# A change to a kernel

A Trainium2 kernel in raw Bass. Each change is traced through the code before it is run; then its result is given, and at the end why.

## The inputs

From the reference program:

~~~python
kernel_name = 'mk_xattn_ffn_d2_seqx_r4_8ca3ec'
~~~

The reference program's inputs, by name, type and shape:

~~~text
x: float32 [64, 128, 256]
ctx_1024: float32 [64, 128, 256]
L0_xattn_Wq: float32 [256, 256]
L0_xattn_bq: float32 [256]
L0_xattn_Wk: float32 [256, 256]
L0_xattn_bk: float32 [256]
L0_xattn_Wv: float32 [256, 256]
L0_xattn_bv: float32 [256]
L0_xattn_Wo: float32 [256, 256]
L0_xattn_bo: float32 [256]
L0_ffn_ln1_w: float32 [256]
L0_ffn_ln1_b: float32 [256]
L0_ffn_ln2_w: float32 [256]
L0_ffn_ln2_b: float32 [256]
L0_ffn_smha_sim: float32 [256, 8]
L0_ffn_smha_gates: float32 [8]
L0_ffn_q_proj: float32 [8, 256, 128]
L0_ffn_k_proj: float32 [8, 256, 128]
L0_ffn_v_proj: float32 [8, 256, 128]
L0_ffn_o_proj: float32 [8, 128, 256]
L0_ffn_moe_sim: float32 [256, 8]
L0_ffn_moe_gates: float32 [8]
L0_ffn_w1: float32 [8, 256, 256]
L0_ffn_w2: float32 [8, 256, 256]
L1_xattn_Wq: float32 [256, 256]
L1_xattn_bq: float32 [256]
L1_xattn_Wk: float32 [256, 256]
L1_xattn_bk: float32 [256]
L1_xattn_Wv: float32 [256, 256]
L1_xattn_bv: float32 [256]
L1_xattn_Wo: float32 [256, 256]
L1_xattn_bo: float32 [256]
L1_ffn_router_w: float32 [8, 256]
L1_ffn_router_b: float32 [8]
L1_ffn_expert_w: float32 [8, 256, 256]
L1_ffn_expert_b: float32 [8, 256]
~~~

## The kernel

This version passes the check below. Parts that the changes do not touch are left out, as marked.

~~~python
from collections import namedtuple
from contextlib import ExitStack
import numpy as np
import concourse.bass as bass
from concourse import mybir
F32 = mybir.dt.float32
F32R = mybir.dt.float32r
BF16 = mybir.dt.bfloat16
U32 = mybir.dt.uint32
I32 = mybir.dt.int32
ALU = mybir.AluOpType
ACT = mybir.ActivationFunctionType
AX = mybir.AxisListType
P = 128
C = 256
KT = C // P
H = 16
D = C // H
E = 8
HID = 128
UH = 4
UNITS = H // UH
LN_EPS = 1e-5
HIDDEN = 1e30
CHUNK = 8
# ... lines 26 to 31 stand in the diff
    return namedtuple("named", values)(*values.values())
def wait(eng, sem, value):
    if isinstance(value, int) and value <= 0:
        return
    eng.wait_ge(sem, value)
def is_(index, value):
    return isinstance(index, int) and index == value
def mm3(pe, out, left, right, first, last):
    pe.matmul(out, left[0], right[0], start=first, stop=False)
    pe.matmul(out, left[1], right[0], start=False, stop=False)
    return pe.matmul(out, left[0], right[1], start=False, stop=last)
class Signals:
    def __init__(self, nc, before=None):
        self.nc, self.before = nc, before
        self.stack, self.all = ExitStack(), []
    def sem(self, name):
        self.all.append(self.stack.enter_context(self.nc.semaphore(name)))
        return self.all[-1]
    def clear_before(self, sp):
        if self.before is not None:
            for sem in self.before.all:
                sp.sem_clear(sem)
# ... lines 54 to 69 stand in the diff
            bits = np.array([rest], np.float32).view(np.uint32) & np.uint32(0xFFFF0000)
            out.append(np.float64(bits.view(np.float32)[0]))
            rest = rest - out[-1]
        return out
    count_q, count_k = np.zeros((P, P)), np.zeros((P, P))
    for j in range(UNITS):
        half, quarter = k % 2 == j // 2, k % 4 == j
        more = 1.5 if j % 2 == j // 2 else 2.0
        for r, (mine, times) in enumerate(((half, 2.0), (quarter, more))):
# ... lines 79 to 96 stand in the diff
        "token": np.arange(N_SEQ)[None, :] * P + k[:, None],
        "tiles": np.tile(np.arange(N_SEQ + E), (P, 1)),
        "rank": np.tile(np.arange(E, 0, -1), (P, 2, 1)),
        "minus_half": np.full((P, 2), -0.5),
        "one": np.ones((P, 1)),
        "euler": np.full((P, 2, E), np.e),
    }
ROWS = [("L0_ffn_smha_gates", E), ("L0_ffn_moe_gates", E), ("L1_ffn_router_b", E)] + [
    (f"{L}_xattn_{n}", C) for L in ("L0", "L1") for n in ("bv", "bo")] + [
    (f"L0_ffn_{n}", C) for n in ("ln1_w", "ln1_b", "ln2_w", "ln2_b")]
FIRST_ROWS = 3 * E + 2 * C
COLUMNS = [(f"{L}_xattn_{n}", 1) for L in ("L0", "L1") for n in ("bq", "bk")] + [
    ("L0_ffn_smha_sim", E), ("L0_ffn_moe_sim", E), ("L1_ffn_router_w", E)]
def layouts(a):
    on_partitions = lambda w: w.reshape(KT, P, -1).transpose(1, 0, 2).reshape(P, -1)
    def score_order(w):
        return w.reshape(-1, UNITS, 2, 2, D).transpose(0, 2, 1, 3, 4).reshape(w.shape)
    def value_order(w):
        return w.reshape(-1, 2, 2, UH, D).transpose(0, 2, 1, 3, 4).reshape(w.shape)
    def output_order(w):
        return w.reshape(KT, 2, UH, D, C).transpose(0, 2, 1, 3, 4).reshape(C, C)
    def attention_weights(wq, wk, wv, wo):
        return np.concatenate([on_partitions(w) for w in (score_order(wq), score_order(wk), value_order(wv),
# ... lines 120 to 128 left out
    qkv = np.concatenate([a[f"L0_ffn_{n}_proj"] for n in "qkv"], 2)
    columns = {**a, "L1_ffn_router_w": a["L1_ffn_router_w"].T}
    expert_b = a["L1_ffn_expert_b"].reshape(E * C)
    return {
        "x": a["x"], "ctx": ctx,
        "constants": np.concatenate([c.reshape(P, -1).astype(np.float32) for c in constants().values()], 1),
        "rows": np.concatenate([a[n] for n, _ in ROWS]),
        "columns": np.concatenate([on_partitions(columns[n]) for n, _ in COLUMNS], 1),
        "expert_b": expert_b,
        "weights0": attention_weights(*(w.T for w in L0)),
        "weights1": np.concatenate([on_partitions(w) for w in qkv] + [w for w in a["L0_ffn_o_proj"]], 1),
        "weights2": np.concatenate([on_partitions(w) for n in ("w1", "w2") for w in a[f"L0_ffn_{n}"]], 1),
        "weights3": attention_weights(*L1),
        "weights4": np.concatenate([on_partitions(w.T) for w in a["L1_ffn_expert_w"]], 1),
    }
def busy(pe, S, bank, count):
    for _ in range(count):
        pe.matmul(S.bank[bank], S.before16, S.before16.unsqueeze(1).broadcast_to([P, 4, P]), start=True, stop=True)
# ... lines 147 to 183 left out
    sb = lambda name, shape, dt=F32: mem.enter_context(nc.sbuf_tensor(f"route_{name}", shape, dt))
# ... lines 185 to 196 left out
        last = pe.matmul(route_banks(S)[3], X.ones[:], R.raw[:, k, :], start=k == 0, stop=k == KT - 1)
# ... lines 198 to 209 left out
        last = pe.matmul(route_banks(S)[1][p % 2], R.raw[:, k, :], X.xT[:, p % 2, k, :], start=k == 0, stop=k == KT - 1)
# ... lines 211 to 216 left out
        last = pe.transpose(route_banks(S)[2][p // GROUP % 2][:, 2 * (p % GROUP) + s, :],
                            X.dotsT[:, p % 2, s * P:(s + 1) * P], S.ident[0:E, 0:E])
# ... lines 219 to 227 left out
def keep_sums(dve, S, X):
    dve.wait_ge(X.sums_made, 1)
    dve.tensor_copy(X.column_sums[:], route_banks(S)[3]).then_inc(X.sums_kept, 1)
    dve.wait_ge(X.sums_kept, 1)
def describe(dve, S, X, at):
    dve.scalar_tensor_tensor(S.rows[:, at, C], S.mean[:, at], -1.0, S.rstd[:, at], ALU.mult, ALU.mult).then_inc(X.meta, 1)
    dve.tensor_copy(S.rows[:, at, C + 1], S.rstd[:, at]).then_inc(X.meta, 1)
    dve.tensor_copy(S.rows[:, at, C + 3].bitcast(U32), S.token[:, at]).then_inc(X.meta, 1)
def offsets(dve, S, R, X, g):
    size = [P, 2 * GROUP, E]
    shift = S.rows[:, 2 * GROUP * g:2 * GROUP * (g + 1), C].unsqueeze(2).broadcast_to(size)
    over = lambda t: t.unsqueeze(1).broadcast_to(size)
    dve.wait_ge(X.meta, 3 if g < S.n_seq // (2 * GROUP) - 1 else 6)
    dve.tensor_tensor(X.offset[:], over(X.column_sums[:]), shift, ALU.mult).then_inc(X.offset_step, 1)
    dve.wait_ge(X.offset_step, 2 * g + 1)
    dve.tensor_tensor(X.offset[:], X.offset[:], over(R.bias[:]), ALU.add).then_inc(X.offset_step, 1)
    dve.wait_ge(X.offset_step, 2 * g + 2)
def attention(nc, S, L, ctx_dram, W, bias, counted, load_next, signals, first, next_norms, next_table, x_dram=None, R=None, X=None):
    NP = S.n_seq // 2
    early, late = slice(0, S.n_seq - 4), slice(S.n_seq - 2, S.n_seq)
# ... lines 248 to 254 stand in the diff
        sem = lambda name: signals.sem(f"{L}_{name}")
        normed = sb("normed", [P, 2, C])
        ctx_in = sb("ctx_in", [P, 2, KT * 2 * P])
        nT = [sb("nT_hi", [P, KT, 2 * P], F32R), sb("nT_lo", [P, KT, 2 * P], F32R)]
        cT = [sb("cT_hi", [P, 2, KT, 2 * P], F32R), sb("cT_lo", [P, 2, KT, 2 * P], F32R)]
# ... lines 260 to 266 stand in the diff
        sums, recip = sb("sums", [P, 2, KT, UH, 2]), sb("recip", [P, 2, KT, UH * 2])
        recip_wide = sb("recip_wide", [P, 2, KT, UH * 2 * D])
        o_raw, o_sb = sb("o_raw", [P, 2, 2, KT * P]), sb("o", [P, KT * P])
        oT = [sb("oT_hi", [P, 2, KT, P], F32R), sb("oT_lo", [P, 2, KT, P], F32R)]
        score_bank = [S.bank[u].rearrange("p (h k) -> p h k", h=UH) for u in range(UNITS)]
        pT_ps = [S.bank[n].rearrange("p (h k) -> p h k", h=UH) for n in (4, 0, 4, 4)]
        o_ps = S.bank[5].rearrange("p (z m q) -> p z m q", z=2, m=KT)
        nT_ps, k_ps = (S.bank[6].rearrange("p (k t) -> p k t", k=KT) for _ in range(2))
        v_ps = S.bank[6].rearrange("p (s c) -> p s c", s=2)
        q_ps = S.bank[7].rearrange("p (k t) -> p k t", k=KT)
        y_ps = S.bank[7].rearrange("p (s c) -> p s c", s=2)
        ctx_loaded = [sem("ctx_even_loaded"), sem("ctx_odd_loaded")]
        n_ready, bo_added, x_done = sem("n_ready"), sem("bo_added"), sem("x_done")
        tn_ready, nhi_ready, nlo_ready = sem("tn_ready"), sem("nhi_ready"), sem("nlo_ready")
        chi_ready, clo_ready = sem("chi_ready"), sem("clo_ready")
        q_made, k_made, v_made, y_made = sem("q_made"), sem("k_made"), sem("v_made"), sem("y_made")
        q_ready, kT_ready, v_ready, v_cleared = sem("q_ready"), sem("kT_ready"), sem("v_ready"), sem("v_cleared")
        halves_ready = sem("halves_ready")
        scores_ready, max_ready, exp_done = sem("scores_ready"), sem("max_ready"), sem("exp_done")
        pT_made, pT_ready, pv_done, o_kept = sem("pT_made"), sem("pT_ready"), sem("pv_done"), sem("o_kept")
        recip_done, recip_spread, recip_turned = sem("recip_done"), sem("recip_spread"), sem("recip_turned")
# ... lines 288 to 294 left out
        def pairs(eng, step, unrolled=False):
# ... lines 296 to 307 left out
        with nc.Block() as block:
# ... lines 309 to 339 left out
            def _(pe):
# ... lines 341 to 356 left out
                def project_v(p, b):
                    pe.wait_ge(kT_ready, p + 1)
                    for s in range(2):
                        for k in range(KT):
                            last = mm3(pe, v_ps[:, s, :], [t[:, b, k, s * P:(s + 1) * P] for t in cT],
                                       [w[:, 2, k, :] for w in (W.hi, W.lo)], k == 0, k == KT - 1)
                    last.then_inc(v_made, 1)
                def project_q(p, m):
                    if m == 0:
                        pe.wait_ge(nlo_ready, p + 1)
                        wait(pe, x_done, p - 2)
                    for k in range(KT):
                        last = mm3(pe, q_ps[:, m, :], [w[:, 0, k, m * P:(m + 1) * P] for w in (W.hi, W.lo)],
                                   [t[:, k, :] for t in nT], k == 0, k == KT - 1)
                    last.then_inc(q_made, 1)
                def project_o(p, s):
                    if s == 0:
                        pe.wait_ge(o_ready, 2 * p + 2)
                        if is_(p, NP - 1) or is_(p, NP - 2):
                            pe.wait_ge(x_done, p)
                        else:
                            pe.wait_ge(q_ready, p + 3)
                    for k in range(KT):
                        last = mm3(pe, y_ps[:, s, :], [t[:, s, k, :] for t in oT],
# ... lines 381 to 395 stand in the diff
                    for i in range(UH):
                        m, e = divmod(i, 2)
                        for u in range(UNITS):
                            at = slice(32 * u, 32 * u + 32)
                            last = pe.matmul(score_bank[u][:, i, :], q_half[at, e, m, s * P:(s + 1) * P],
                                             kT[at, b, m, s * P:(s + 1) * P], start=False, stop=True,
                                             skip_group_check=True)
                    last.then_inc(scores_ready, 1)
                def turn_p(p, k):
                    wait(pe, exp_done, UP * p + k + 1)
                    if k % UNITS != 1:
                        wait(pe, pT_ready, UP * p + k - (k % UNITS == 2))
                    for i in range(UH):
                        last = pe.transpose(pT_ps[k % UNITS][:, i, :], probs[:, k % UNITS, i, :], S.ident[:])
                    last.then_inc(pT_made, 1)
                def times_v(p, b, k):
                    s, u = divmod(k, UNITS)
                    m, e = divmod(u, 2)
                    wait(pe, pT_ready, UP * p + k + 1)
                    if u == 0:
                        wait(pe, o_kept, 2 * p + s)
# ... lines 417 to 423 stand in the diff
                    pe.wait_ge(recip_spread, 2 * p + s + 1)
                    for m in range(KT):
                        last = pe.transpose(o_ps[:, 1, m, :], recip_wide[:, s, m, :], S.ident[:])
                    last.then_inc(recip_turned, 1)
                def step(p, b):
                    for s in range(2):
                        before = (p, b, UNITS) if s else (p - 1, 1 - b, UP)
                        exists = s == 1 or not is_(p, 0)
                        score(p, b, s)
                        if exists:
                            turn_p(before[0], before[2] - 1)
                        if s == 0 and more(p, 1):
                            project_v(p + 1, 1 - b)
                        if s == 1 and more(p, 2):
                            project_k(p + 2, b)
                        if exists:
                            for u in range(UNITS, 0, -1):
                                times_v(before[0], before[1], before[2] - u)
                        turn_p(p, UNITS * s)
                        if exists:
                            turn_recip(before[0], before[2] // UNITS - 1)
                        for half in range(2):
                            if s == 0 and more(p, 1):
                                project_q(p + 1, half)
                            if s == 1 and not is_(p, 0):
                                project_o(p - 1, half)
# ... lines 450 to 464 left out
                pairs(pe, step)
                turn_p(NP - 1, UP - 1)
# ... lines 467 to 469 left out
                for u in range(UNITS, 0, -1):
                    times_v(NP - 1, 1, UP - u)
# ... lines 472 to 489 left out
            def _(act):
                def norm(p):
                    wait(act, tn_ready, p)
                    for s in range(2):
                        n = 2 * p + s
                        last = act.activation(normed[:, s, :], S.x[:, n, :], ACT.Identity, bias=S.shift[:, bass.ds(n, 1)],
                                              scale=S.rstd[:, bass.ds(n, 1)])
                    last.then_inc(n_ready, 1)
                def keep_k(p, b):
                    act.wait_ge(k_made, p + 1)
                    wait(act, scores_ready, 2 * (p - 1))
                    for m in range(KT):
                        last = act.activation(kT[:, b, m, :], k_ps[:, m, :], ACT.Identity, bias=bias.k[:, m:m + 1])
                    last.then_inc(kT_ready, 1)
                def round_n(p):
                    act.wait_ge(tn_ready, p + 1)
                    wait(act, q_made, 2 * p)
                    act.activation(nT[0][:], nT_ps, ACT.Copy).then_inc(nhi_ready, 1)
                def round_c(p, b):
                    act.wait_ge(ctx_loaded[b], 8 * (p - b) + 16)
                    wait(act, v_made, p - 1)
                    act.activation(cT[0][:, b].rearrange("p k t -> p (k t)"), ctx_in[:, b], ACT.Copy
                                   ).then_inc(chi_ready, 1)
                def keep_q(p):
                    act.wait_ge(q_made, 2 * p + 2)
                    wait(act, halves_ready, p)
                    for m in range(KT):
                        last = act.activation(q_sb[:, m, :], q_ps[:, m, :], ACT.Identity, bias=bias.q[:, m:m + 1])
# ... lines 518 to 528 stand in the diff
                    last.then_inc(exp_done, 1)
                def step(p, b):
                    if more(p, 2):
                        round_c(p + 2, b)
                    for u in range(UNITS):
                        exps(p, u)
                    if more(p, 1):
                        keep_q(p + 1)
                    if more(p, 2):
                        round_n(p + 2)
                    for u in range(UNITS):
                        exps(p, UNITS + u)
                    if more(p, 2):
                        keep_k(p + 2, b)
                    if more(p, 3):
                        if first and is_(p, 1):
                            act.wait_ge(late_ready, 1)
                        if is_(p, HEAD - 1 if first else NP - 4):
                            act.wait_ge(late_ready, 2 if first else 1)
                        norm(p + 3)
                def round_w(n):
# ... lines 550 to 567 left out
                pairs(act, step, True)
                if not first:
                    act.activation(S.warm[:], S.one, ACT.Sqrt)
                    keep_x(act, S, X, 0)
                    keep_x(act, S, X, 1)
                    keep_dots(act, S, X, 0)
                    keep_x(act, S, X, 2)
                    keep_dots(act, S, X, 1)
                for n in range(next_norms):
                    act.wait_ge(next_step, (VAR_STEPS, SECOND_STEPS)[n])
                    act.activation(S.root[:, early], S.var[:, early], ACT.Sqrt).then_inc(next_root, 1)
                if not first:
                    keep_x(act, S, X, 3)
                    keep_dots(act, S, X, 2)
                    keep_dots(act, S, X, 3)
                act.activation(S.warm[:], S.one, next_table)
            @block.vector
            def _(dve):
                def rest_n(p):
                    dve.wait_ge(nhi_ready, p + 1)
                    dve.tensor_tensor(nT[1][:], nT_ps, nT[0][:].bitcast(F32), ALU.subtract).then_inc(nlo_ready, 1)
# ... lines 589 to 606 stand in the diff
                    dve.tensor_copy(probsT[:, k % UNITS], pT_ps[k % UNITS]).then_inc(pT_ready, 1)
                def invert(p, s):
                    dve.wait_ge(exp_done, UP * p + (s + 1) * UNITS)
                    wait(dve, recip_spread, 2 * p + s - 1)
                    dve.reciprocal(recip[:, s], sums[:, s].rearrange("p m h e -> p m (h e)")).then_inc(recip_done, 1)
                def keep_o(p, s):
                    n = 2 * p + s
                    dve.wait_ge(pv_done, UP * p + (s + 1) * UNITS)
                    dve.wait_ge(recip_turned, n + 1)
                    wait(dve, o_done, n - 1)
                    dve.tensor_copy(o_raw[:, s].rearrange("p z c -> p (z c)"), S.bank[5]).then_inc(o_kept, 1)
                def residual(p):
                    dve.wait_ge(y_made, 2 * p + 2)
                    dve.wait_ge(bo_added, p + 1)
                    two = S.x[:, bass.ds(2 * p, 2), :]
                    dve.tensor_tensor(two, y_ps, two, ALU.add).then_inc(x_done, 1)
                def stats(p):
                    dve.wait_ge(x_done, p + 1)
                    for s in range(2):
                        n = 2 * p + s
                        last = dve.bn_stats(S.stats[:, n, :], S.x[:, n, :])
                    last.then_inc(stats_done, 1)
                def step(p, b):
                    for s in range(2):
                        before = (p, 0) if s else (p - 1, 1)
                        exists = s == 1 or not is_(p, 0)
                        row_max(p, UNITS * s)
                        if exists:
                            keep_p(before[0], UNITS * before[1] + UNITS - 1)
# ... lines 636 to 638 left out
                        if exists:
                            keep_o(*before)
# ... lines 641 to 680 left out
                if not first:
                    dve.memset(v_pad[:], 0.0).then_inc(v_cleared, 1)
# ... lines 683 to 706 left out
                pairs(dve, step, True)
                chain = Norm(dve, next_step)
                keep_p(NP - 1, UP - 1)
# ... lines 710 to 734 left out
            def _(pool):
# ... lines 736 to 739 left out
                def split_q(p):
# ... lines 741 to 743 left out
                    for e in range(2):
                        last = pool.tensor_tensor(q_half[:, e].rearrange("p k t -> p (k t)"), flat,
                                                  S.head_half[:, e:e + 1].broadcast_to([P, KT * 2 * P]), ALU.mult)
                    last.then_inc(halves_ready, 1)
                def add_bo(p):
                    pool.wait_ge(n_ready, p + 1)
                    for s in range(2):
                        n = 2 * p + s
                        last = pool.tensor_tensor(S.x[:, n, :], S.x[:, n, :], bias.o[:], ALU.add)
                    last.then_inc(bo_added, 1)
                def spread(p, s):
                    pool.wait_ge(recip_done, 2 * p + s + 1)
                    wait(pool, recip_turned, 2 * p + s - 1)
                    narrow = recip[:, s].rearrange("p m g -> p (m g)").unsqueeze(2).broadcast_to([P, KT * 2 * UH, D])
                    pool.tensor_tensor(recip_wide[:, s].rearrange("p m (g d) -> p (m g) d", d=D), narrow,
                                       S.one.unsqueeze(2).broadcast_to([P, KT * 2 * UH, D]), ALU.mult).then_inc(recip_spread, 1)
# ... lines 760 to 784 left out
                def root(at, n):
                    pool.wait_ge(late_step, VAR_STEPS * n)
                    pool.tensor_tensor(S.rstd[:, at], S.var[:, at], S.minus_half[:, 0:1].broadcast_to([P, at.stop - at.start]),
                                       ALU.pow).then_inc(late_root, 1)
                if first:
                    pool.memset(v_pad[:], 0.0).then_inc(v_cleared, 1)
# ... lines 791 to 795 left out
                pairs(pool, step, True)
# ... lines 797 to 801 left out
def normalize_gate(dve, chain, G):
# ... lines 803 to 805 left out
    then(dve.tensor_tensor(G.sim[:], G.sim[:], G.norm[:].unsqueeze(1).broadcast_to([P, KT, E]), ALU.mult))
# ... lines 807 to 812 left out
def gate_tiles(sb, n, summed):
    more = 0 if summed else 1
    count = {"summed": summed, "logit_made": 1 + more, "half": 5 + more, "steps": 10 + more}
# ... lines 816 to 821 left out
        last = pe.matmul(out[:, 0:E], left[1][k], columns[:, k, 0:E], start=False, stop=k == KT - 1)
# ... lines 823 to 846 left out
        last = dve.max(T.best[:, i, :], T.logit[:, i, :])
# ... lines 848 to 856 left out
        last = dve.max(T.order[:, i, :], T.key[:, i, :])
    then(last)
def gate_after(dve, T, out, exp_done, step, index, ready):
    then = gate_chain(dve, T, step, index, T.half)
# ... lines 861 to 863 left out
        last = ts(T.active[:, i, :], T.key[:, i, :], T.order[:, i, 1:2], T.none[:, i:i + 1], ALU.is_ge, ALU.mult)
    then(last)
    then(dve.scalar_tensor_tensor(T.active[:], T.logit[:], 0.0, T.active[:], ALU.is_gt, ALU.add))
    dve.wait_ge(exp_done, index + 1)
    then(dve.scalar_tensor_tensor(T.exp[:], T.exp[:], 1.0, T.active[:], ALU.max, ALU.mult))
    then(dve.tensor_reduce(T.total[:], T.exp[:], AX.X, ALU.add))
    then(dve.reciprocal(T.total[:], T.total[:]))
    for i in each:
        last = ts(out[:, i, :], T.exp[:, i, :], T.total[:, i:i + 1], None, ALU.mult)
    last.then_inc(ready, 1)
def parities(eng, count, step, ahead=2, begin=0, unrolled=False):
    if unrolled:
        for n in range(begin, count):
            step(n, n % 2)
        return
    for n in range(begin, ahead):
# ... lines 880 to 886 left out
def mixture_attention(nc, S, L, W, G, ln_w, ln_b, next_ln, hs_dram, load_next, signals):
    NS = S.n_seq
    late, early = slice(NS - 4, NS), slice(0, NS - 2)
    Q3 = 3 * HID
    ORDER = (3, 0, 1, 2, 5, 4, 7, 6)
    with ExitStack() as mem:
        def sb(name, shape, dt=F32):
            return mem.enter_context(nc.sbuf_tensor(f"{L}_{name}", shape, dt))
# ... lines 895 to 905 left out
        neg_max, row_sum, row_scale = sb("neg_max", [P, 1]), sb("row_sum", [P, 1]), sb("row_scale", [P, 1])
# ... lines 907 to 918 left out
        names = ("n_made scaled n_ready squared guarded rooted tn_ready nhi_ready nlo_ready first_made first_read "
                 "gate_step gate_exp gate_ready kept q_even_made q_odd_made even_added odd_read odd_added "
                 "turned qkT_ready scored max_ready exp_done recip_done pT_made pT_ready attn_made "
# ... lines 922 to 936 left out
        with nc.Block() as block:
# ... lines 938 to 960 left out
            def _(pe):
# ... lines 962 to 990 left out
                def score(s):
                    pe.wait_ge(M.qkT_ready, s + 1)
                    wait(pe, M.pT_ready, s)
                    pe.matmul(scores, qkT[:, 0, :], qkT[:, 1, :], start=True, stop=True).then_inc(M.scored, 1)
                def turn_p(s):
                    pe.wait_ge(M.exp_done, s + 1)
                    wait(pe, M.pT_ready, s)
                    pe.transpose(pT_ps, probs[:], S.ident[:]).then_inc(M.pT_made, 1)
                def times_v(s, b):
                    pe.wait_ge(M.pT_ready, s + 1)
# ... lines 1001 to 1050 left out
            def _(act):
                def norm(s, b):
                    wait(act, M.tn_ready, s - 1)
                    act.activation(normed[:, b, :], S.x[:, s, :], ACT.Identity, bias=S.shift2[:, bass.ds(s, 1)],
                                   scale=S.rstd2[:, bass.ds(s, 1)]).then_inc(M.n_made, 1)
                def first_ln(s):
                    wait(act, M.o_even_added, 4 * (s - 1) + 1)
                    act.activation(y[:], S.x[:, s, :], ACT.Identity, bias=S.shift[:, bass.ds(s, 1)],
# ... lines 1059 to 1087 left out
                def exps(s):
                    act.wait_ge(M.max_ready, s + 1)
                    wait(act, M.pT_made, s)
                    wait(act, M.recip_done, s)
                    act.activation(probs[:], masked[:], ACT.Exp, bias=neg_max[:], scale=-1.0, accum_out=row_sum[:]).then_inc(M.exp_done, 1)
                def keep_p(s):
                    act.wait_ge(M.pT_made, s + 1)
                    wait(act, M.attn_made, s)
                    act.activation(probsT[:], pT_ps, ACT.Copy).then_inc(M.pT_ready, 1)
# ... lines 1097 to 1175 left out
            def _(dve):
# ... lines 1177 to 1183 left out
                def gate_first(s):
                    dve.wait_ge(M.first_made, s + 1)
                    dve.wait_ge(M.rooted, s + 1)
                    gate_before(S, dve, T, G, dots_ps.unsqueeze(1), M.gate_step, s)
# ... lines 1188 to 1204 left out
                def row_max(s):
                    dve.wait_ge(M.scored, s + 1)
                    wait(dve, M.exp_done, s)
                    dve.memset(S.carrier[:, 0:1], 0.0)
                    dve.tensor_tensor_reduce(masked[:], scores, S.hidden[:], 1.0, LARGEST, ALU.add, ALU.min, neg_max[:]
                                             ).then_inc(M.max_ready, 1)
                def sum_scale(s):
                    dve.wait_ge(M.exp_done, s + 1)
# ... lines 1213 to 1281 left out
                def affine_next():
                    w, b = (t[:].unsqueeze(1).broadcast_to([P, 2, C]) for t in next_ln)
# ... lines 1284 to 1341 left out
            def _(pool):
# ... lines 1343 to 1374 left out
                def step(s, b):
# ... lines 1376 to 1390 left out
                    halves = S.minus_half[:, 0:1].broadcast_to([P, 4])
# ... lines 1392 to 1417 left out
def mixture_mlp(nc, S, L, W, G, ln_w, ln_b, hs_dram, load_next, signals):
    NS = S.n_seq
    NP = NS // 2
    late = slice(NS - 2, NS)
    early = slice(0, NS - 2)
    with ExitStack() as mem:
        def sb(name, shape, dt=F32):
            return mem.enter_context(nc.sbuf_tensor(f"{L}_{name}", shape, dt))
# ... lines 1426 to 1456 left out
        with nc.Block() as block:
            @block.sync
            def _(sp):
# ... lines 1460 to 1470 left out
                parities(sp, NP, step, 4, begin=4)
# ... lines 1472 to 1701 left out
            def _(pool):
# ... lines 1703 to 1709 left out
                def affine(p):
                    pool.wait_ge(M.n_made, p)
                    wide = lambda t: t[:].unsqueeze(1).broadcast_to([P, 2, C])
# ... lines 1713 to 1734 left out
def routed_experts(nc, S, L, W, R, X, bias_dram, out_dram, signals):
    NP = S.n_seq // 2
    early, late = slice(0, S.n_seq - 4), slice(S.n_seq - 4, S.n_seq)
# ... lines 1738 to 1746 left out
    with ExitStack() as mem:
        def sb(name, shape, dt=F32):
            return mem.enter_context(nc.sbuf_tensor(f"{L}_{name}", shape, dt))
# ... lines 1750 to 1766 left out
        bias = sb("bias", [P, E, C], F32R)
# ... lines 1768 to 1777 left out
        names = ("set bias_loaded bias_rounded bias_split whi_ready wlo_ready shifted logit_step gate_step logits_ready exp_done "
# ... lines 1779 to 1784 left out
        with nc.Block() as block:
# ... lines 1786 to 1807 left out
            def _(pe):
                def places(g):
# ... lines 1810 to 1812 left out
                    pe.matmul(flat(place_ps[g % 2]), S.before16, flat(chosen[:, g]), start=True, stop=True)
                    for s in range(GS - 1):
                        rest = GS - 1 - s
                        last = pe.matmul(place_ps[g % 2][:, s + 1:, :], X.ones16[:],
                                         chosen[:, g, s, :].unsqueeze(1).broadcast_to([P, rest, E]),
                                         start=False, stop=True, skip_group_check=True)
                    if g:
                        pe.wait_ge(M.so_far_ready, g)
                        last = pe.matmul(place_ps[g % 2], X.ones16[:],
                                         so_far16[:, g - 1, :].unsqueeze(1).broadcast_to([P, GS, E]),
                                         start=False, stop=True, skip_group_check=True)
# ... lines 1824 to 1828 left out
                for p in range(GROUP, NP):
# ... lines 1830 to 1834 left out
                    if p == GROUP + 1:
                        places(0)
                    if p >= 2 * GROUP and p % GROUP == 2:
                        places(p // GROUP - 1)
                turn_logits(NP - 1)
                places(NG - 1)
# ... lines 1841 to 1848 left out
                def load_experts(n):
                    at = slice(LOADED * n, LOADED * (n + 1))
                    return nc.values_load_multi_w_load_instructions(
                        expert_at[0:1, at], [pe.engine], min_val=0, max_val=E - 1,
                        skip_runtime_bounds_check_because="the table's entries end in a minimum with E - 1")[1]
                def times_w(t, e):
                    pick = lambda w, k: w[:, k, bass.ds(e, 1), :].rearrange("p e c -> p (e c)")
                    wait(pe, M.y_ready, t - NT + 1)
                    pe.matmul(y_ps[t % NT], minus_two[:], bias[:, bass.ds(e, 1), :].rearrange("p e c -> p (e c)"),
# ... lines 1858 to 1879 left out
            def _(act):
# ... lines 1881 to 1883 left out
                for p in range(GROUP, NP):
# ... lines 1885 to 1887 left out
                    if p == GROUP + 1 or p > 2 * GROUP and p % GROUP == 2:
                        act.wait_ge(M.logits_ready, p // GROUP)
                        act.activation(exp[:], logit[:], ACT.Exp).then_inc(M.exp_done, 1)
# ... lines 1891 to 1893 left out
                act.activation(exp[:], logit[:], ACT.Exp).then_inc(M.exp_done, 1)
# ... lines 1895 to 1898 left out
                def norm_m(t):
# ... lines 1900 to 1902 left out
                    act.activation(m_normed[:, t % NT, :], tile[:, b, 0:C], ACT.Identity, bias=tile[:, b, C:C + 1],
# ... lines 1904 to 1915 left out
            def _(dve):
                tt = dve.tensor_tensor
                wide = lambda t: t[:].unsqueeze(2).broadcast_to([P, GS, E])
                over = lambda t: t.unsqueeze(1).broadcast_to([P, GS, E])
# ... lines 1920 to 1926 left out
                def choose(g):
                    at = slice(GS * g, GS * (g + 1))
                    by_token = lambda t: t.unsqueeze(2).broadcast_to([P, GS, E])
# ... lines 1930 to 1936 left out
                    then(dve.tensor_reduce(top[:], logit[:], AX.X, ALU.max))
# ... lines 1938 to 1940 left out
                    then(dve.tensor_reduce(order[:], tied[:], AX.X, ALU.max))
                    tt(chosen[:, g], over(S.rank[:, 0, :]), wide(order), ALU.is_equal).then_inc(M.chosen_ready, 1)
                    dve.wait_ge(M.chosen_ready, g + 1)
                    then(dve.tensor_reduce(mine[:, g, :], chosen[:, g].rearrange("p s e -> p e s"), AX.X, ALU.add))
# ... lines 1945 to 1949 left out
                def weigh(g):
                    then = chain(M.weighed, 3 * g)
                    dve.wait_ge(M.exp_done, g + 1)
                    then(dve.tensor_reduce(total[:], exp[:], AX.X, ALU.add))
                    then(dve.reciprocal(weight[:, g, :], total[:]))
                    then(dve.tensor_copy(S.rows[:, GS * g:GS * (g + 1), C + 2], weight[:, g, :]))
                def address(g):
# ... lines 1957 to 1960 left out
                    then(dve.tensor_reduce(slot[:], place[:], AX.X, ALU.add))
                    dve.tensor_copy(slots[:, GS * g:GS * (g + 1)], slot[:]).then_inc(M.slots_ready, 1)
                def table():
                    then = chain(M.table_step, 0)
                    c0, c1, c2, c3 = (sums[:, n, :] for n in range(4))
                    new = slice(E, 2 * E)
                    dve.wait_ge(M.count_made, 1)
                    then(dve.tensor_copy(count[:], count_ps[0:1, :]))
                    then(tt(many[:], count[:].unsqueeze(2).broadcast_to([1, E, TOKENS // P]),
                            S.token[0:1, :].unsqueeze(1).broadcast_to([1, E, TOKENS // P]), ALU.is_gt))
                    then(dve.tensor_reduce(c0[:, new], many[:], AX.X, ALU.add))
# ... lines 1972 to 1974 left out
                    by_tile = lambda t: t.unsqueeze(1).broadcast_to([1, TILES, E])
                    then(tt(passed[:], S.tiles[0:1, :].unsqueeze(2).broadcast_to([1, TILES, E]), by_tile(c3[:, new]), ALU.is_ge))
                    then(tt(passed_tiles[:], passed[:], by_tile(c0[:, new]), ALU.mult))
                    then(dve.tensor_reduce(expert[:], passed[:], AX.X, ALU.add))
                    then(dve.tensor_reduce(begun[:], passed_tiles[:], AX.X, ALU.add))
# ... lines 1980 to 1999 left out
                def split_bias():
                    dve.wait_ge(M.bias_loaded, 16)
                    dve.scalar_tensor_tensor(minus_two[:], S.ident[:, 0:1].broadcast_to([P, P]), -1.0,
                                             S.ident[:, 1:2].broadcast_to([P, P]), ALU.mult, ALU.subtract).then_inc(M.bias_rounded, 1)
                    dve.tensor_copy(bias_hi, bias_row).then_inc(M.bias_rounded, 1)
                    dve.wait_ge(M.bias_rounded, 2)
                    dve.scalar_tensor_tensor(bias[:].rearrange("p e c -> p (e c)"), bias_hi.bitcast(F32), S.ident[:, 1:2],
# ... lines 2007 to 2038 left out
            def _(pool):
                pool.wait_ge(late_step, VAR_STEPS)
                pool.tensor_tensor(S.rstd[:, late], S.var[:, late], S.minus_half[:, 0:1].broadcast_to([P, 4]), ALU.pow
                                   ).then_inc(late_root, 1)
                pool.wait_ge(X.meta, 3)
                for s in range(S.n_seq):
# ... lines 2045 to 2049 left out
                    pool.indirect_dma_start(sorted_rows, bass.IndirectOffsetOnAxis(slots[:, s:s + 1], 0),
                                            S.rows[:, s, :], None).then_inc(M.scattered_most if s == S.n_seq - 5 else M.scattered, 16)
# ... lines 2052 to 2057 left out
def load_x(dma, S, a, n):
    at = slice(n * CHUNK, (n + 1) * CHUNK)
    dma.dma_start(S.x[:, at, :], a["x"][at].rearrange("s t c -> t s c")).then_inc(S.x_loaded[n], 16)
def x_stats(dve, S, n, begin, count):
    dve.wait_ge(S.x_loaded[n], 16)
    for s in range(n * CHUNK + begin, n * CHUNK + begin + count):
        last = dve.bn_stats(S.stats[:, s, :], S.x[:, s, :])
    last.then_inc(S.x_measured, 1)
def setup(nc, S, a, gates, R):
    loaded, columns_loaded, gates_loaded = S.sem("setup_loaded"), S.sem("columns_loaded"), S.sem("gates_loaded")
    S.weights_loaded, S.rows_loaded = S.sem("weights0_loaded"), S.sem("rows_loaded")
    S.x_loaded = [S.sem(f"x{n}_loaded") for n in range(S.n_seq // CHUNK)]
    S.x_measured = S.sem("x_measured")
    first = slice(0, CHUNK)
    step, worked, squared, made, rooted = (S.sem(f"setup_{n}") for n in ("step", "worked", "squared", "made", "rooted"))
    chunk_step, chunk_root, gate_step = S.sem("chunk_step"), S.sem("chunk_root"), S.sem("gates_step")
    rows = lambda begin, end: (S.row_tile[:, begin:end], a["rows"][begin:end].partition_broadcast(P))
    S.load_rows = lambda dma: dma.dma_start(*rows(FIRST_ROWS, sum(w for _, w in ROWS))).then_inc(S.rows_loaded, 16)
# ... lines 2076 to 2083 left out
    S.finish_gates = finish_gates
    with nc.sbuf_tensor("setup_ones", [P, P], F32) as ones, nc.Block() as block:
        @block.sync
        def _(sp):
            sp.dma_start(S.columns[:], a["columns"]).then_inc(columns_loaded, 16)
            sp.dma_start(*rows(0, 3 * E)).then_inc(gates_loaded, 16)
# ... lines 2090 to 2094 left out
        def _(act):
            act.dma_start(S.raw[:, 0:4 * KT * C], a["weights0"]).then_inc(S.weights_loaded, 16)
            act.dma_start(*rows(3 * E, FIRST_ROWS)).then_inc(loaded, 16)
            for n, G in enumerate(gates):
# ... lines 2099 to 2104 left out
        def _(pe):
            for n, G in enumerate(gates):
# ... lines 2107 to 2110 left out
        def _(dve):
# ... lines 2112 to 2116 left out
            for n, G in enumerate(gates):
                measure_gate(dve, chain, G, S.bank[n], squared, n)
            for begin in (0, 4):
                x_stats(dve, S, 0, begin, 4)
# ... lines 2121 to 2126 left out
        def _(pool):
            pool.wait_ge(loaded, 2 * 16)
            pool.wait_ge(chunk_step, VAR_STEPS)
            pool.tensor_tensor(S.rstd[:, first], S.var[:, first], S.minus_half[:, 0:1].broadcast_to([P, CHUNK]), ALU.pow
                               ).then_inc(chunk_root, 1)
def program(nc, a, out):
    with ExitStack() as mem:
        def sb(name, shape, dt=F32):
            return mem.enter_context(nc.sbuf_tensor(name, shape, dt))
        S = Named()
        S.n_seq = a["x"].shape[0]
        S.sem = lambda name: mem.enter_context(nc.semaphore(name))
        S.bank = [mem.enter_context(nc.psum_tensor(f"bank{n}", [P, 512], F32))[:] for n in range(8)]
        S.rows = sb("x_all", [P, S.n_seq, ROW])
        S.x = S.rows[:, :, 0:C]
        S.stats = sb("stats", [P, S.n_seq, 6])
        S.mean, S.var, S.root = (sb(n, [P, S.n_seq]) for n in ("mean", "var", "root"))
        S.rstd, S.rstd2 = sb("rstd", [P, S.n_seq]), sb("rstd2", [P, S.n_seq])
        S.shift, S.shift2 = S.var, S.root
        S.raw = sb("raw_weights", [P, 2 * E * KT * C])
        S.ffn_normed = sb("ffn_normed", [P, 2, C])
        S.carrier, S.warm = sb("carrier", [P, 2]), sb("warm", [P, 1])
        def parts(tile, widths):
            ends = np.cumsum(widths)
            return [tile[:, int(e) - w:int(e)] for e, w in zip(ends, widths)]
        shapes = {n: c.shape[1:] for n, c in constants().items()}
        widths = [int(np.prod(s)) for s in shapes.values()]
        S.constants = sb("constants", [P, sum(widths)])
# ... lines 2155 to 2162 stand in the diff
        row = dict(zip([n for n, _ in ROWS], parts(S.row_tile, [w for _, w in ROWS])))
        S.columns = sb("columns", [P, KT * sum(w for _, w in COLUMNS)])
        column = dict(zip([n for n, _ in COLUMNS], parts(S.columns, [KT * w for _, w in COLUMNS])))
        by_expert = lambda name: column[name].rearrange("p (k e) -> p k e", k=KT)
        def gate(name, split):
            return named(sim=by_expert(f"{name}_sim"), work=sb(f"{name}_work", [P, KT, E]), norm=sb(f"{name}_norm", [P, E]),
                         split=sb(f"{name}_split", [P, KT, 2 * E], F32R)[:] if split else None, gates=row[f"{name}_gates"])
        B = {L: named(q=column[f"{L}_bq"], k=column[f"{L}_bk"], v=row[f"{L}_bv"], o=row[f"{L}_bo"])
             for L in ("L0_xattn", "L1_xattn")}
        ln1, ln2 = ((row[f"L0_ffn_{n}_w"], row[f"L0_ffn_{n}_b"]) for n in ("ln1", "ln2"))
        attention_gate, mlp_gate = gate("L0_ffn_smha", False), gate("L0_ffn_moe", True)
        R = named(raw=by_expert("L1_ffn_router_w"), split=sb("router_split", [P, KT, 2 * E], F32R)[:],
                  bias=row["L1_ffn_router_b"])
        hs_dram = nc.dram_tensor("hs", a["x"].shape, F32).ap()
        def weights(own, name, shape):
            return [own.enter_context(nc.sbuf_tensor(f"{name}_{part}", shape, F32R)) for part in ("hi", "lo")]
        weights_loaded = [S.sem(f"weights{n}_loaded") for n in range(1, 5)]
        def load_weights(n):
            def start(dma):
                source = a[f"weights{n}"]
                dma.dma_start(S.raw[:, 0:source.shape[1]], source).then_inc(weights_loaded[n - 1], 16)
# ... lines 2184 to 2191 left out
        with ExitStack() as own:
# ... lines 2193 to 2195 left out
            ends = np.cumsum([KT * (Q3 + (E if e == 1 else 0)) for e in range(E)])
            W.hi, W.lo = ([t[:, int(end) - KT * width:int(end)].rearrange("p (k w) -> p k w", k=KT)
                           for end, width in zip(ends, [Q3 + (E if e == 1 else 0) for e in range(E)])] for t in flat)
# ... lines 2199 to 2205 left out
            before, signals = signals, Signals(nc, signals)
            mixture_attention(nc, S, "M1", W, attention_gate, *ln1, ln2, hs_dram, load_weights(2), signals)
            before.stack.close()
        with ExitStack() as own:
# ... lines 2210 to 2213 left out
            before, signals = signals, Signals(nc, signals)
            mixture_mlp(nc, S, "M2", W, mlp_gate, *ln2, hs_dram, load_weights(3), signals)
            before.stack.close()
        X = routing(nc, mem, S.sem)
        with ExitStack() as own:
            W = Named()
            W.hi, W.lo = weights(own, "W3", [P, 4, KT, C])
            before, signals = signals, Signals(nc, signals)
            attention(nc, S, "L1", a["ctx"], W, B["L1_xattn"], False, load_weights(4), signals, False, 1, ACT.Exp, R=R, X=X)
            before.stack.close()
        with ExitStack() as own:
# ... lines 2225 to 2227 left out
            before, signals = signals, Signals(nc, signals)
            routed_experts(nc, S, "M4", W, R, X, a["expert_b"], out, signals)
            before.stack.close()
            signals.stack.close()
def kernel(**inputs):
# ... lines 2233 to 2236 left out
    for name, value in layouts({n: np.asarray(v) for n, v in inputs.items()}).items():
        value = np.ascontiguousarray(value)
# ... lines 2239 to 2243 left out
~~~

## The check

Each version is built for the chip and then run in the instruction-level simulator with its race detector on. The run must end, and the outputs must be finite and agree with the reference within bounds. A version can fail by a data race, a semaphore race, a deadlock, NaN or inf, wrong values, a read of memory that it has not written, or a refusal by the build. The simulator fills memory that was never written with NaN and refuses most reads of bytes that still belong to an earlier tile.

## Change 1, to the kernel above

~~~diff
--- before.py
+++ after.py
@@ -26,6 +26,8 @@
 ROW = C + 4
 N_SEQ = 64
 LARGEST = 3e38
+FULL_GROUPS = 32 - 6
+LATE = 3 * FULL_GROUPS
 class Named:
     pass
 def named(**values):
@@ -54,16 +56,14 @@
 def constants():
     k = np.arange(P)
     causal = k[:, None] <= k[None, :]
-    pairs, triples = 2 * 32 - 6 - 12, 12
-    of_three = (2.0 ** np.array([75, 24, -27]), np.array([0.0, 2.0 ** -51, 1.0]), 2.0 ** 51)
-    of_two = (2.0 ** np.array([63, -20]), np.array([0.0, 2.0 ** -20]), 2.0 ** 63)
-    hide_q, hide_k, begin = np.zeros((2, P, P)), np.zeros((2, P, P)), 0
-    for n, (rows, keys, later) in enumerate([of_three] * triples + [of_two] * pairs):
-        end = begin + len(rows)
+    rows, keys, later = 2.0 ** np.array([75, 24, -27]), np.array([0.0, 2.0 ** -51, 1.0]), 2.0 ** 51
+    hide_q, hide_k = np.zeros((2, P, P)), np.zeros((2, P, P))
+    for n, begin in enumerate(range(0, P, 3)):
+        end = min(begin + 3, P)
         for u in range(UNITS):
-            at = (n // 32, 32 * u + (n if n < 32 else n - 32 + 6))
-            hide_q[at][begin:end], hide_k[at][begin:end], hide_k[at][end:] = rows, keys, later
-        begin = end
+            at = (0, 32 * u + 6 + n) if n < FULL_GROUPS else (1, 32 * u + n - FULL_GROUPS)
+            hide_q[at][begin:end], hide_k[at][begin:end] = rows[:end - begin], keys[:end - begin]
+            hide_k[at][end:] = later
     def thirds(v):
         out, rest = [], np.float64(v)
         for _ in range(3):
@@ -79,18 +79,17 @@
             for n, part in enumerate(thirds(-np.log(times))):
                 count_q[32 * j + 3 * r + n] = mine
                 count_k[32 * j + 3 * r + n] = mine * part
-    counted = (k % 32 < 6)[:, None]
     def packed(v):
         bits = v.astype(np.float32).view(np.uint32) >> np.uint32(16)
         return np.ascontiguousarray(bits.astype(np.uint16)).view(np.float32)
     return {
         "ident": np.eye(P),
         "hidden": np.where(causal.T, 0.0, HIDDEN),
-        "hide_q": packed(hide_q[0]),
-        "hide_k": packed(hide_k[0]),
-        "rest_q": packed(np.where(counted, count_q, hide_q[1])),
-        "rest_k": packed(hide_k[1]),
-        "rest_count_k": packed(np.where(counted, count_k, hide_k[1])),
+        "mask_q": packed(hide_q[0] + count_q),
+        "mask_k": packed(hide_k[0]),
+        "mask_count_k": packed(hide_k[0] + count_k),
+        "late_q": packed(hide_q[1]),
+        "late_k": packed(hide_k[1]),
         "head_half": (k[:, None] // D % 2 == np.arange(2)[None, :]) * -D ** -0.5,
         "before": packed(1.0 * (k[:, None] < k[None, :])),
         "region": np.tile(np.arange(E) * (N_SEQ * P + P), (P, 1)),
@@ -248,7 +247,7 @@
     HEAD = 10 if first else 2
     second, third = slice(CHUNK, 3 * CHUNK), slice(3 * CHUNK, S.n_seq)
     UP = 2 * UNITS
-    rest_k16 = S.rest_count_k16 if counted else S.rest_k16
+    mask_k16 = S.mask_count_k16 if counted else S.mask_k16
     with ExitStack() as mem:
         def sb(name, shape, dt=F32):
             return mem.enter_context(nc.sbuf_tensor(f"{L}_{name}", shape, dt))
@@ -260,7 +259,7 @@
         q_sb = sb("q", [P, KT, 2 * P])
         q_half = sb("q_half", [P, 2, KT, 2 * P])
         kT = sb("kT", [P, 2, KT, 2 * P])
-        v_pad = sb("v_pad", [P, 2, 2, 2, 2 * UH, 32])
+        v_pad = sb("v_pad", [P, 2, 2, H * 2 * D + 2 * D])
         probs = sb("probs", [P, UNITS, UH, P])
         probsT = sb("probsT", [P, UNITS, UH, P])
         neg_max = sb("neg_max", [P, UNITS, UH])
@@ -381,15 +380,18 @@
                                    [w[:, 3, k, :] for w in (W.hi, W.lo)], k == 0, k == KT - 1)
                     last.then_inc(y_made, 1)
                 def score(p, b, s):
-                    for q16, k16, start in ((S.hide_q16, S.hide_k16, True), (S.rest_q16, rest_k16, False)):
-                        for u in range(UNITS):
-                            at = slice(32 * u, 32 * u + 32)
-                            if start:
-                                wait(pe, exp_done, UP * p + UNITS * (s - 1) + u + 1)
-                            if start and u == 0:
-                                wait(pe, pT_ready, UP * p + UNITS * (s - 1) + 2)
-                            pe.matmul(score_bank[u], q16[at, :], k16[at, :].unsqueeze(1).broadcast_to([32, UH, P]),
-                                      start=start, stop=True, skip_group_check=not start)
+                    for u in range(UNITS):
+                        at = slice(32 * u, 32 * u + 32)
+                        wait(pe, exp_done, UP * p + UNITS * (s - 1) + u + 1)
+                        if u == 0:
+                            wait(pe, pT_ready, UP * p + UNITS * (s - 1) + 2)
+                        pe.matmul(score_bank[u], S.mask_q16[at, :], mask_k16[at, :].unsqueeze(1).broadcast_to([32, UH, P]),
+                                  start=True, stop=True)
+                    for u in range(UNITS):
+                        at = slice(32 * u, 32 * u + 32)
+                        pe.matmul(score_bank[u][:, :, LATE:], S.late_q16[at, :],
+                                  S.late_k16[at, LATE:].unsqueeze(1).broadcast_to([32, UH, P - LATE]),
+                                  start=False, stop=True, skip_group_check=True)
                     if s == 0:
                         pe.wait_ge(halves_ready, p + 1)
                         pe.wait_ge(kT_ready, p + 1)
@@ -417,7 +419,7 @@
                     if k == 0:
                         pe.wait_ge(v_ready, p + 1)
                     for i in range(UH):
-                        last = pe.matmul(o_ps[32 * i:32 * (i + 1), 0, m, :], v_pad[:, b, s, e, UH * m + i, :],
+                        last = pe.matmul(o_ps[32 * i:32 * (i + 1), 0, m, :], v_pad[:, b, s, 32 * (2 * UH * e + UH * m + i):32 * (2 * UH * e + UH * m + i + 1)],
                                          probsT[:, u, i, :], start=u == 0, stop=True, skip_group_check=True)
                     last.then_inc(pv_done, 1)
                 def turn_recip(p, s):
@@ -518,11 +520,14 @@
                     last.then_inc(q_ready, 1)
                 def exps(p, k):
                     s, u = divmod(k, UNITS)
-                    act.wait_ge(max_ready, UP * p + k + 1)
+                    maxima = (UNITS + 1) * (2 * p + s)
+                    act.wait_ge(max_ready, maxima + (u + 2 if u else 1))
                     wait(act, pT_made, UP * p + k - UNITS + 1)
                     if u == 0:
                         wait(act, recip_done, 2 * p + s - 1)
                     for i in range(UH):
+                        if u == 0 and i == 2:
+                            act.wait_ge(max_ready, maxima + 2)
                         last = act.activation(probs[:, k % UNITS, i, :], score_bank[u][:, i, :], ACT.Exp,
                                               bias=neg_max[:, u, i:i + 1], scale=-1.0,
                                               accum_out=sums[:, s, u // 2, i, u % 2:u % 2 + 1])
@@ -589,18 +594,17 @@
                 def keep_v(p, b):
                     dve.wait_ge(v_made, p + 1)
                     wait(dve, pv_done, UP * (p - 1))
-                    for e in range(2):
-                        half = slice(e * P, (e + 1) * P)
-                        for s in range(2):
-                            last = dve.tensor_tensor(
-                                v_pad[:, b, s, e, :, e * D:(e + 1) * D],
-                                v_ps[:, s, half].rearrange("p (h d) -> p h d", d=D),
-                                bias.v[:, half].rearrange("p (h d) -> p h d", d=D), ALU.add)
+                    by_head = lambda v: v.rearrange("p (e h d) -> p e h d", e=2, d=D)
+                    for s in range(2):
+                        places = v_pad[:, b, s].rearrange("p (e x) -> p e x", e=2)[:, :, 0:2 * UH * 32]
+                        last = dve.tensor_tensor(places.rearrange("p e (h c) -> p e h c", c=32)[:, :, :, 0:D],
+                                                 by_head(v_ps[:, s, :]), by_head(bias.v), ALU.add)
                     last.then_inc(v_ready, 1)
                 def row_max(p, k):
                     dve.wait_ge(scores_ready, 2 * p + k // UNITS + 1)
                     u = k % UNITS
-                    dve.tensor_reduce(neg_max[:, u, :], score_bank[u], AX.X, ALU.min).then_inc(max_ready, 1)
+                    for heads in (slice(0, 2), slice(2, UH)) if u == 0 else (slice(0, UH),):
+                        dve.tensor_reduce(neg_max[:, u, heads], score_bank[u][:, heads], AX.X, ALU.min).then_inc(max_ready, 1)
                 def keep_p(p, k):
                     dve.wait_ge(pT_made, UP * p + k + 1)
                     wait(dve, pv_done, UP * p + k - UNITS + 1)
@@ -2155,8 +2159,8 @@
         c = dict(zip(shapes, parts(S.constants, widths)))
         S.ident, S.hidden, S.head_half, S.minus_half = c["ident"], c["hidden"], c["head_half"], c["minus_half"]
         S.one = c["one"]
-        S.hide_q16, S.hide_k16, S.rest_q16, S.rest_k16, S.rest_count_k16, S.before16 = (
-            c[n].bitcast(BF16) for n in ("hide_q", "hide_k", "rest_q", "rest_k", "rest_count_k", "before"))
+        S.mask_q16, S.mask_k16, S.mask_count_k16, S.late_q16, S.late_k16, S.before16 = (
+            c[n].bitcast(BF16) for n in ("mask_q", "mask_k", "mask_count_k", "late_q", "late_k", "before"))
         S.region, S.token, S.tiles = c["region"], c["token"], c["tiles"]
         S.rank, S.euler = (c[n].rearrange("p (s e) -> p s e", e=E) for n in ("rank", "euler"))
         S.row_tile = sb("rows", [P, sum(w for _, w in ROWS)])
~~~

### Trace

1. Hunks in order.
   - New constants `FULL_GROUPS` = 26 and `LATE` = 78.
   - `constants()`: the causal mask is built from groups of three rows only. The names become `mask_q`, `mask_k`, `mask_count_k`, `late_q`, `late_k`.
   - `mask_k16` picks the counted or uncounted keys.
   - `v_pad` becomes `[P, 2, 2, 544]`.
   - `score` (PE, banks 0 to 3): one full mask matmul per unit, then one narrow matmul on columns 78 to 127.
   - `times_v`: flat index into `v_pad`.
   - `exps` (ACT): new `max_ready` counts and a second wait at `i == 2` of unit 0.
   - `keep_v` (DVE): one add per `s` instead of two.
   - `row_max` (DVE): unit 0 is reduced in two instructions, each incrementing `max_ready`.
   - `program`: the bitcast names follow the new constants.

2. Mask placement. `range(0, P, 3)` gives 43 groups. Groups 0 to 25 go to rows `32*u + 6 + n`, that is 6 to 31. Groups 26 to 42 go to plane 1, rows 0 to 16. Count rows are `3*r + n`, 0 to 5, so `hide_q[0] + count_q` never overlaps. Group 26 begins at 78 = `LATE`. The last group is 126..127 and uses `rows[:2]`, `keys[:2]`.

3. Mask values. In a group, query 0 meets 0, 2^24, 2^75 and then 2^126; query 1 meets 0, 2^-27, 2^24 and then 2^75; query 2 meets 0, 2^-78, 2^-27 and then 2^24. Visible entries get at most 2^-27, hidden ones at least 2^24, and nothing overflows fp32. Does dropping columns below 78 lose anything in plane 1? Its keys are zero there, because `hide_k[at][end:]` starts after `begin` >= 78. Queries below 78 have their columns from 78 on hidden by plane 0 through `later`. The values hold, and powers of two are exact in bf16.

4. Narrow matmul. Output `score_bank[u][:, :, LATE:]` is `[128, 4, 50]`, 200 columns inside one bank. The moving operand starts 156 bytes into a bf16 row, which is element aligned. The preceding mask matmul has `start=True` over all 512 columns and 128 partitions, so every bit is set and `start=False` adds. Unit u always writes bank u from row tile u, so no two row tiles meet in a bank. The waits on `exp_done` and `pT_ready` (the latter for bank 0, reused by `pT_ps[1]`) still precede the first write of each bank.

5. `v_pad`. `rearrange("p (e x) ...", e=2)` gives x = 272. For e = 0, head h goes to 32h..32h+15. For e = 1 it goes to 272+32h, which is slot 256+32h at offset 16. `times_v` reads `32 * (8e + 4m + i)`, at most 480..511. The last data is 272+224 = 496..511. This matches the former layout `e * D:(e + 1) * D`. The other halves are zero from `memset(v_pad[:], 0.0)`, which covers all 544. The add has three free dimensions (2, 8, 16), which fits the three-dimensional patterns that the Trainium skill's page on DVE scalar operands gives tensor-tensor. Growth is 512 bytes per partition; the whole total is not printed.

6. `max_ready` counts. DVE now makes 5 increments per half step: two for unit 0, one each for units 1 to 3. For p=0, s=0: ACT unit 0 waits for 1, then 2 at i=2; units 1, 2, 3 wait for 3, 4, 5. For p=0, s=1: maxima = 5, so 6, 7, then 8, 9, 10. For p=31, s=1: maxima = 315, ending at 320. Only DVE increments it and it rises in queue order, so the counts are consistent. No other printed line waits on `max_ready`.

7. What do the two engines touch between counts maxima+1 and maxima+2? DVE runs `tensor_reduce(neg_max[:, 0, 2:4], score_bank[0][:, 2:4], ...)`. ACT, released by `act.wait_ge(max_ready, maxima + 1)`, runs `activation(probs[:, 0, 0, :], score_bank[0][:, 0, :], ...)` and then head 1. Byte-wise these are disjoint: heads 0 and 1 against 2 and 3, and `neg_max` columns likewise.

8. Does disjointness suffice in PSUM? `score_bank[0]` is `S.bank[0]`, one 2 KiB bank, and both operands span all 128 partitions. The Trainium skill's page on PSUM says that ScalarE and VectorE may not access one bank in the same partitions at once. It says reads against reads and disjoint columns collide too, with wrong data returned. The guard must therefore be by bank. The old code waited for the whole reduction before any Exp.

9. Does another line keep ACT out? For `u == 0` the remaining waits are `pT_made` and `recip_done`; both concern earlier units and neither follows the second reduction. The `i == 2` wait comes only after heads 0 and 1 were issued. DVE issues the second reduce directly behind the first with no wait on ACT. So the overlap is open in every half step. When ACT is otherwise idle it is the expected timing, since the split lets Exp start early.

10. Other places. Units 1 to 3 keep one reduction, so ACT reads a bank only after DVE has left it. The rewrite of `neg_max[:, 0, :]` in the next half step follows `scores_ready`, which PE reaches only after that unit's `exp_done`. The constants rename keeps five packed arrays, and every printed use has a new name.

11. Weighing. Mask, `v_pad` layout, space and counts hold on the printed lines. The one open access pair is ACT's Exp of heads 0 and 1 against DVE's reduction of heads 2 and 3 in bank 0. It is met in the first half step. The forecast is a PSUM bank conflict between two unordered readers. The doubt is that the checker might count only byte overlaps with a write, in which case the version would pass.

Verdict before the run: it fails with a data race (chance of passing: 39 in 100).

### Result

The version failed with a data race.

~~~text
PsumBankConflict: PSUM bank conflict (core 0): Activation READ(bank0) and the earlier DVE READ(bank0) both use PSUM bank 0, partitions 0-31, and nothing orders them: the earlier instruction is DVE instruction #63 and engine Activation is only synchronized with DVE instructions through #62.
Prior Instruction I-6016 : DVE TensorReduce out=[dt.float32@L0_neg_max_set+2:[[16, 128], [1, 2]]] in=[dt.float32@bank0_set+256:[[512, 128], [128, 2], [1, 128]]] op=AluOpType.min axis=AxisListType.X  update:S[L0_max_ready]++1
Current Instruction I-3774 : ACT Activation wait:S[L0_max_ready]>=1 out=[dt.float32@L0_probs_set:[[2048, 128], [1, 128]], dt.float32@L0_sums_set:[[32, 128], [1, 1]]] in=[dt.float32@bank0_set:[[512, 128], [1, 128]], dt.float32@L0_neg_max_set:[[16, 128], [1, 1]], -1, 0] func=ActivationFunctionType.Exp 
~~~

## Trying a fix

Steps 7 to 9 found this: DVE #63 is the reduction of bank0 from +256, and the Activation waiting on `L0_max_ready` >= 1 is ordered only through #62. ACT must enter bank 0 after both increments, so unit 0 has to wait for `maxima + 2`.

~~~diff
--- before.py
+++ after.py
@@ -522,11 +522,9 @@
                     s, u = divmod(k, UNITS)
                     maxima = (UNITS + 1) * (2 * p + s)
-                    act.wait_ge(max_ready, maxima + (u + 2 if u else 1))
+                    act.wait_ge(max_ready, maxima + u + 2)
                     wait(act, pT_made, UP * p + k - UNITS + 1)
                     if u == 0:
                         wait(act, recip_done, 2 * p + s - 1)
                     for i in range(UH):
-                        if u == 0 and i == 2:
-                            act.wait_ge(max_ready, maxima + 2)
                         last = act.activation(probs[:, k % UNITS, i, :], score_bank[u][:, i, :], ACT.Exp,
                                               bias=neg_max[:, u, i:i + 1], scale=-1.0,
~~~

The wait for `maxima + 2` puts every Exp of unit 0 behind both reductions of bank 0. Units 1 to 3 still wait for `maxima + 3` to `maxima + 5`, which matches five increments per half step, so no count is missing. DVE's second reduction waits on nothing from ACT, so no cycle arises. What remains is a fault that the early stop hid, in the narrow mask matmul, the `v_pad` add or a left-out line. Chance of passing: 90 in 100.

The patched version passed the check.

The pass confirms that ordering unit 0's Exps behind both reductions cures the fault, and it adds no other order; the patched version was not run on a chip. It gives up the early start of heads 0 and 1, so the split in `row_max` no longer releases anything early. "DVE's second reduction waits on nothing from ACT" is too broad: it stands behind `scores_ready`, which follows the previous half step's `exp_done`. That still makes no cycle.

## Why change 1 failed

The deciding rule is in the Trainium skill's page on PSUM: two engines may not use one bank and 32-partition quadrant at the same time, reads with reads and disjoint columns included. Before the change, one reduction per unit raised `max_ready`, and each Exp waited for it. On a chip, reads that really overlap end in an error status and mostly wrong data. This kernel was not run on one.

The trace in hindsight. The forecast of the failure was right. Steps 7 to 9 decided it. Recounting gives the same figures: 43 mask groups, `LATE` 78, 200 output columns, last value element 511, `max_ready` ending at 320. The doubt in step 11, that only byte overlaps with a write might count, is settled by the message, which reports two reads. The patched version keeps the mask and `v_pad` changes of steps 2 to 5 and the five increments of step 6, so these stand in the simulator as parts of one run. Step 9's remark that overlap is the expected timing was a guess about the schedule; the message shows missing order, not timing. Step 11 counts space among the things that hold on the printed lines, although step 5 had rightly left the total open; only the build's acceptance of the version settles it.

To carry over. When a reduction out of a PSUM bank is split so that another engine can start earlier, check that the other engine's access waits for every part that touches the same bank in the same 32-partition quadrants; disjoint columns and read-only access do not make it safe.
